# A change to a kernel

A Trainium2 kernel in raw Bass. Each change is traced through the code before it is run; then its result is given, and at the end why.

## The inputs

From the reference program:

~~~python
kernel_name = 'mk_adaln_d1_jaxref_r2_789f65'
~~~

The reference program's inputs, by name, type and shape:

~~~text
L0_attn_x: float32 [4, 2048, 512]
L0_attn_W_in: float32 [512, 1024]
L0_attn_conv_w: float32 [512, 1, 3]
L0_attn_W_B: float32 [512, 16]
L0_attn_W_C: float32 [512, 16]
L0_attn_W_delta: float32 [512, 512]
L0_attn_delta_base: float32 [512]
L0_attn_W_tau: float32 [512, 512]
L0_attn_A_log: float32 [512, 16]
L0_attn_W_out: float32 [512, 512]
L0_ffn_gate_W: float32 [512, 8]
L0_ffn_W1: float32 [8, 512, 256]
L0_ffn_b1: float32 [8, 256]
L0_ffn_W2: float32 [8, 256, 512]
L0_ffn_b2: float32 [8, 512]
L0_ffn_Ws1: float32 [512, 256]
L0_ffn_bs1: float32 [256]
L0_ffn_Ws2: float32 [256, 512]
L0_ffn_bs2: float32 [512]
L0_ffn_route_scale: float32 []
L0_c: float32 [4, 512]
L0_wmod: float32 [512, 3072]
~~~

## The kernel

This version passes the check below. Parts that the changes do not touch are left out, as marked.

~~~python
from contextlib import ExitStack
import numpy as np
import concourse.bass as bass
from concourse import mybir
ALU = mybir.AluOpType
ACT = mybir.ActivationFunctionType
F32 = mybir.dt.float32
BF16 = mybir.dt.bfloat16
AX_X = mybir.AxisListType.X
P = 128
BANK = 512
LN_EPS = 1e-5
# ... lines 13 to 21 stand in the diff
    T = BANK
    TPB = T // P
    TB = 2 * T
    NQ = NB * L // T
    NK = NQ // 2
    NU = NK * G
    NC = NU * N
    QPB = L // T
    E = gate_W.shape[1]
    EX = E + 1
    HID = W1.shape[3]
    HT = HID // P
    MODS = wmod.shape[1] // D
    M_SA, M_CA, M_GA, M_SB, M_CB, M_GB = range(6)
    WIN = 2 * N
    BROW = 64
    AW = 3 * G
    AWB = 3
    HB = 6
# ... lines 41 to 54 left out
    u_d = dram("u_rows", [NK, G, P, TB])
# ... lines 56 to 59 left out
    with ExitStack() as ctx:
        ctx.enter_context(nc.allow_non_contiguous_dma(reason="tables and slices of blocks"))
        def sb(name, shape, dt=F32):
            return ctx.enter_context(nc.sbuf_tensor(name, shape, dt))
        def sem(name):
            return ctx.enter_context(nc.semaphore(name))
        def ge(eng, s, value):
            if value > 0:
                eng.wait_ge(s, value)
        ps = ctx.enter_context(nc.psum_tensor("ps", [P, 8, BANK], F32))
        JOB_BANK, JOB_BANKS, X_BANK = 0, 4, 4
# ... lines 71 to 76 left out
        coef = sb("coef", [P, N, G])
# ... lines 78 to 87 stand in the diff
        rs_sb = sb("rs_sb", [P, 1])
        wbc_sb = sb("wbc_sb", [P, G, 2 * N])
# ... lines 90 to 103 stand in the diff
        hT = sb("hT", [P, G * T])
        uu = sb("uu", [P, G, T])
# ... lines 106 to 109 left out
        rstdA = sb("rstdA", [P, TPB, 2])
# ... lines 111 to 117 stand in the diff
        statsF = sb("statsF", [P, TPB, 6])
# ... lines 119 to 125 stand in the diff
            return ap.rearrange("p a b -> p (a b)")
        bct = bc_sb[0:2 * N, 0:T]
        b_parts = bc_sb[2 * N:3 * N, :].bitcast(BF16).rearrange("n (j t) -> n j t", j=3)
        gT = bc_sb[0:EX, 0:T]
        fold_b2g = w2r[0:EX, 0, 0, :]
# ... lines 131 to 143 stand in the diff
        wdT = flat(x1[:]).rearrange("p (k n) -> p k n", k=G)
        wtau = flat(xn[:]).rearrange("p (k n) -> p k n", k=G)
# ... lines 146 to 158 left out
        NH = 2 * NQ
# ... lines 160 to 163 left out
        ld, ld_pads, ld_val = sem("setup_loads"), sem("halo_tokens_loaded"), sem("val_weights_loaded")
        silu_done, a_done, mod_mm, wdt_mm, base_mm, mod_t = (
            sem("silu_done"), sem("a_done"), sem("mod_mm"), sem("wdt_mm"), sem("base_mm"), sem("mod_columns"))
# ... lines 167 to 173 stand in the diff
                kp = "(k p) n -> p k n"
                sp.dma_start(cs, cT.rearrange(kp, p=P)).then_inc(ld_c, 16)
# ... lines 176 to 188 left out
                sp.dma_start(wval, W_val).then_inc(ld_val, 16)
# ... lines 190 to 196 stand in the diff
                sp.dma_start(rs_sb[:], route_scale.partition_broadcast(P)).then_inc(ld, 16)
                sp.dma_start(wbc_sb[:], W_BC.rearrange(kp, p=P)).then_inc(ld, 16)
# ... lines 199 to 259 left out
            def _(dve):
                v = nc.vector
                count = [0]
                def done(ins):
                    count[0] += 1
                    ins.then_inc(setup_v, 1)
# ... lines 266 to 283 left out
                for i in range(2):
                    done(v.tensor_scalar(signs[0:NB, i, :], signs[0:NB, i, :], -1.0, None, ALU.add))
                    done(v.tensor_scalar(mags[0:NB, i, :], mags[0:NB, i, :], 0.25, None, ALU.max))
                dve.wait_ge(setup_v, 14)
# ... lines 288 to 294 stand in the diff
                done(v.tensor_scalar(inv_kappa[:], absA, 1.0 / DA_EPS, None, ALU.mult))
                done(v.reciprocal(coef[:], absA))
# ... lines 297 to 326 left out
                for side in range(2):
                    done(v.tensor_tensor(vhalo[:, :, side * NQ:(side + 1) * NQ],
                                         ps[:, 6, 0:G * NH].rearrange("p (g i) -> p g i", g=G)[:, :, side * NQ:(side + 1) * NQ],
                                         tapc[:, 2 * side, :].unsqueeze(2).broadcast_to([P, G, NQ]), ALU.mult))
                dve.wait_ge(setup_v, count[0])
# ... lines 332 to 339 stand in the diff
        thinv_done, hC_done = sem("tanh_times_inverse_done"), sem("hC_done")
        B_ready, uB_done, p1_done, pw_done, bu_done, scan_done = (
            sem("B_ready"), sem("uB_done"), sem("abar_plus_1_done"), sem("weighted_done"), sem("bu_done"), sem("scan_done"))
# ... lines 343 to 356 stand in the diff
        h_ld, gy_ld, wo_ld, b2_ld, g_st = (
            sem("h_loaded"), sem("gated_y_loaded"), sem("w_out_loaded"), sem("b2_loaded"), sem("gates_stored"))
# ... lines 359 to 362 left out
        mm_out, mm_t2, mm_log, mm_gT, mm_w1, mm_w2 = (
            sem("mm_out"), sem("mm_t2"), sem("mm_log"), sem("mm_gT"), sem("mm_w1"), sem("mm_w2"))
        ev_out, ev_t2, ev_log, ev_gT, ev_w1, ev_w2 = (
            sem("ev_out"), sem("ev_t2"), sem("ev_log"), sem("ev_gT"), sem("ev_w1"), sem("ev_w2"))
        f_dga, f_stat, f_sqrt, f_rstd, f_xn, f_top, f_gates, gelu_done, gated_hid = (
            sem("f_diagonal"), sem("f_stats"), sem("f_sqrt"), sem("f_rstd"), sem("f_normalized"), sem("f_top_steps"),
            sem("f_gates"), sem("gelu_done"), sem("gated_hidden"))
        NF = 6
        NS = len(stage)
# ... lines 372 to 379 left out
        def has(q):
            return 0 <= q < NQ
# ... lines 382 to 389 left out
        def adds(c):
            return (N - 1) * (c // N) + c % N
# ... lines 392 to 396 left out
        def sync_slot(sp, H, r):
# ... lines 398 to 436 left out
            if 0 <= c + 1 < NC:
# ... lines 438 to 441 left out
                sp.dma_start(Cb[:, (c + 1) % 2, :], c_d[k, n, :].partition_broadcast(P)).then_inc(C_ld[(c + 1) % 2], 16)
            def load_unit(u):
                k, g = divmod(u, G)
                if g == 0:
                    sp.wait_ge(st_delta, 64 * k + 48)
                if g == 2:
                    sp.wait_ge(st_delta, 64 * (k + 1))
                ge(sp, abar_done, N * (u - 1))
# ... lines 450 to 463 stand in the diff
                ge(sp, B_ready, G * N * (k - 1))
# ... lines 465 to 521 left out
            half = slice((qa % 2) * T, (qa % 2 + 1) * T)
            if r == 11:
# ... lines 524 to 534 stand in the diff
                load_w1(qf, r - 12)
            if r == 16 and has(qf):
                sp.wait_ge(ev_gT, qf + 1)
# ... lines 538 to 551 stand in the diff
            if r == 24:
# ... lines 553 to 594 left out
        def act_window(act, H, w):
# ... lines 596 to 619 left out
            def take_t(q, gs):
                if has(q):
                    ge(act, st_delta, 32 * q)
                    for g in gs:
                        act.wait_ge(mm_t, G * q + g + 1)
                        s.activation(hTv[:, g, :], ps[:, bank_of["t", q, g], :], ACT.Identity,
                                     bias=col(q // QPB, M_SA, g), scale=col(q // QPB, M_CA, g)).then_inc(ev_t, 1)
            def take_gate(q, ms):
                if has(q):
                    for m in ms:
                        act.wait_ge(mm_gate, G * q + m + 1)
                        s.activation(xa[:, m, :], ps[:, bank_of["gate", q, m], :], ACT.Identity).then_inc(ev_gate, 1)
# ... lines 632 to 645 stand in the diff
                    act.wait_ge(ev_gate, G * (q + 1))
                    s.activation(xa[:], xa[:], ACT.Silu).then_inc(silu_g, 1)
# ... lines 648 to 670 stand in the diff
                        act.wait_ge(mm_t2, G * q + g + 1)
                        s.activation(hf[:, g, :], ps[:, bank_of["t2", q, g], :], ACT.Identity,
                                     bias=col(q // QPB, M_SB, g), scale=col(q // QPB, M_CB, g)).then_inc(ev_t2, 1)
            def take_w1(q, e):
                if has(q):
# ... lines 676 to 694 stand in the diff
            def at(place):
                if w % 4 == 1 and place in ("logs", 0):
# ... lines 697 to 709 left out
                if w == 2:
                    if place == "squared":
                        take_gate(qa, (2, 3))
                    if place == "half logs" and has(qf):
                        act.wait_ge(f_stat, (TPB + 1) * (qf + 1))
# ... lines 715 to 737 stand in the diff
                        take_w1(qf, 1)
                if w == 4:
# ... lines 740 to 746 stand in the diff
                    if place == 3:
                        take_w1(qf, 4)
                if w == 5:
                    if place == "start":
                        take_w1(qf, 5)
                    if place == "logs":
                        gelu(qf, 1)
                if w == 6:
                    if place == "start":
# ... lines 756 to 792 left out
        def pe_jobs(H, r):
            qa, qn, qf, qp = H + 2, H + 3, H - 2, H - 3
            table = {
                0: [("val", qa, 2), ("val", qa, 3)],
# ... lines 797 to 806 stand in the diff
                30: [("w2", qf, 7)], 31: [("val", qn, 0), ("val", qn, 1)],
            }
# ... lines 809 to 820 stand in the diff
        bank_of, before, last, held = {}, {}, [None] * JOB_BANKS, [-1000 - i for i in range(JOB_BANKS)]
        for H in WINDOWS:
# ... lines 823 to 827 left out
        def taken(j):
            kind, q, i = j
            if kind == "t":
                return ev_t, G * q + i + 1
            if kind == "gate":
                return ev_gate, G * q + i + 1
            if kind == "val":
# ... lines 835 to 840 stand in the diff
                return ev_out, TPB * q + i + 1
# ... lines 842 to 848 stand in the diff
                return ev_w1, HT * EX * q + i + 1
            return ev_w2, 12 * q + i + 1
        def pe_slot(pe, H, r):
# ... lines 852 to 856 left out
            def job(j):
# ... lines 858 to 929 left out
                elif kind == "w2":
# ... lines 931 to 939 left out
                    if grp == 2:
# ... lines 941 to 947 stand in the diff
# ... lines 948 to 952 left out
                for half in range(2):
                    mm = t.matmul(ps[:, X_BANK + 2 * ((c + 1) % 2) + half, :], pick[lo:lo + 3 * N, n:n + 1].broadcast_to([3 * N, P]),
# ... lines 955 to 961 stand in the diff
            qa, qn, qf, qp = H + 2, H + 3, H - 2, H - 3
            def X(c):
                return flat(ps[:, X_BANK + 2 * (c % 2):X_BANK + 2 * (c % 2) + 2, :])
            def times_u(c):
# ... lines 966 to 973 stand in the diff
                    dve.wait_ge(uB_done, c + 1)
                    v.scalar_tensor_tensor(X(c), abar[:, c % 4, :], 1.0, X(c), ALU.add, ALU.mult).then_inc(p1_done, 1)
# ... lines 976 to 982 left out
            def times_ratio(c):
                if 0 <= c < NC:
                    u = unit(c)
                    dve.wait_ge(pw_done, c + 1)
                    v.scalar_tensor_tensor(X(c), nrd[:, u % 2, :], inv_kappa[:, c % N, u % G:u % G + 1], X(c), ALU.add,
                                           ALU.mult).then_inc(bu_done, 1)
            def scan(c):
# ... lines 990 to 999 stand in the diff
                    v.bn_stats(st[:, tt, :], src[:, tt, :]).then_inc(sm, 1)
                dve.wait_ge(sm, base_ + TPB)
                for tt in range(TPB):
                    ins = v.bn_aggr(mom[:, tt, :], st[:, tt, :])
                ins.then_inc(sm, 1)
            def rstd_of(rstd, mom, sm, i):
# ... lines 1006 to 1054 stand in the diff
                    n = [5 * q]
                    def step(ins):
                        n[0] += 1
                        ins.then_inc(b_split, 1)
                        dve.wait_ge(b_split, n[0])
                    dve.wait_ge(ev_bc, q + 1)
                    ge(dve, st_b, 16 * q)
                    for j in range(3):
                        step(v.tensor_copy(b_parts[:, j, :], o))
                        if j < 2:
# ... lines 1065 to 1100 stand in the diff
                if r == 26 and has(qn):
                    dve.wait_ge(a_sqrt, qn + 1)
# ... lines 1103 to 1105 left out
            def late():
# ... lines 1107 to 1110 left out
                for tt in {5: (0,), 6: (1,), 7: (2, 3)}.get(r, ()):
                    if has(qf):
                        dve.wait_ge(x1_ld[tt], 16 * (qf + 1))
                    add_x1("out", qf, 4 * qf + tt, mm_out, ev_out)
# ... lines 1115 to 1127 stand in the diff
                if r == 15 and has(qf):
                    dve.wait_ge(mm_gT, qf + 1)
                    ge(dve, st_c, 16 * min(qa + 1, NQ))
# ... lines 1131 to 1137 stand in the diff
                if r == 22 and has(qn):
                    dve.wait_ge(ax_ld, 16 * (qn + 1))
                    stats_of(xa, statsA, momA, a_stat, qn * (TPB + 1))
                if r in (28, 29, 30, 31):
                    add_x1("w2", qf, 12 * qf + 4 + r - 28, mm_w2, ev_w2)
# ... lines 1143 to 1149 left out
        def pool_slot(pool, H, r):
            gp_ = nc.gpsimd
            c = WIN * H + r
            qa, qn, qf, qp = H + 2, H + 3, H - 2, H - 3
            def times_C(c):
                if 0 <= c < NC:
                    u = unit(c)
# ... lines 1157 to 1173 stand in the diff
                    pool.wait_ge(inv_done, c + 1)
                    pool.wait_ge(th_done, c + 1)
                    gp_.tensor_tensor(inv[:, c % 6, :], inv[:, c % 6, :], th[:, c % 2, :], ALU.mult).then_inc(thinv_done, 1)
            def normalize(dst, src, rstd, done):
                for tt in range(TPB):
                    ins = gp_.tensor_scalar(dst[:, tt, :], src[:, tt, :], rstd[:, tt, 0:1], rstd[:, tt, 1:2], ALU.mult, ALU.add)
                ins.then_inc(done, 1)
            def gating(q, p):
                if has(q):
# ... lines 1183 to 1195 stand in the diff
                        pool.wait_ge(nr_exp, u + 1)
                        ge(pool, gy_st, 16 * (u - 1))
                        gp_.tensor_tensor(gy[:], delta[:, u % 2, :], nrd[:, u % 2, :], ALU.mult).then_inc(nr_product, 1)
                    if place == 1:
                        pool.wait_ge(nr_product, u + 1)
                        gp_.tensor_scalar(gy[:], gy[:], 1.0, -2.0, ALU.mult, ALU.add).then_inc(nr_minus, 1)
# ... lines 1202 to 1207 stand in the diff
                newton(c // N + 1, r - 7)
            if r in (25, 26, 27):
                newton(c // N + 1, r - 25)
# ... lines 1211 to 1218 stand in the diff
                gating(qf, r - 19)
# ... lines 1220 to 1267 left out
def kernel(**inputs):
# ... lines 1269 to 1273 left out
    NB, L, D = a["L0_attn_x"].shape
    E, _, H = a["L0_ffn_W1"].shape
    G = D // 128
# ... lines 1277 to 1282 left out
    laid = {
# ... lines 1284 to 1300 left out
        "wmod": a["L0_wmod"],
# ... lines 1302 to 1308 stand in the diff
    for name, arr in laid.items():
# ... lines 1310 to 1316 left out
~~~

## The check

Each version is built for the chip and then run in the instruction-level simulator with its race detector on. The run must end, and the outputs must be finite and agree with the reference within bounds. A version can fail by a data race, a semaphore race, a deadlock, NaN or inf, wrong values, a read of memory that it has not written, or a refusal by the build. The simulator fills memory that was never written with NaN and refuses most reads of bytes that still belong to an earlier tile.

## Change 1, to the kernel above

~~~diff
--- before.py
+++ after.py
@@ -13,9 +13,10 @@
 DA_EPS = float(np.float32(1e-6))
 DELTA_HI = 1e18
 INV_GUARD = 1e-18
-Y_CAP = 1e18
+Y_CAP = 1e9
+NO_SCORE = 3e38
 def adaln_mamba_moe(nc, x, W_val, W_gate, taps, W_BC, W_deltaT, delta_base, W_tau, A_log, W_out, gate_W, W1, b1, W2, b2,
-                    route_scale, cT, wmod, ident, onehot, earlier, out):
+                    route_scale, cT, wmod, ident, onehot, out):
     NB, L, D = x.shape
     G = D // P
     N = A_log.shape[1]
@@ -78,10 +79,10 @@
         delta_lo = sb("delta_lo", [P, G])
         tau_bias = sb("tau_bias", [P, G])
         consts = sb("consts", [P, 2])
+        minus_one = sb("minus_one", [P, 1])
         modc = sb("modc", [P, MODS * G, NB])
         tapc = sb("tapc", [P, 3, G])
         vhalo = sb("vhalo", [P, G, 2 * NQ])
-        low = sb("low", [P, E, E])
         b1_sb = sb("b1_sb", [P, EX * HT])
         b2g = sb("b2g", [EX, D])
         gw_sb = sb("gw_sb", [P, G, E])
@@ -90,14 +91,14 @@
         dga = sb("dga", [P, G, P])
         delta = sb("delta", [P, 2, TB])
         nrd = sb("nrd", [P, 2, TB])
-        us = sb("us", [P, TB])
+        us = sb("us", [P, 2, TB])
         gy = sb("gy", [P, TB])
         Cb = sb("Cb", [P, 2, TB])
         Brow = sb("Brow", [BROW + 3 * N, TB], BF16)
         inv = sb("inv", [P, 6, TB])
         th = sb("th", [P, 2, TB])
         abar = sb("abar", [P, 4, TB])
-        hs = sb("hs", [P, 2, TB])
+        hs = sb("hs", [P, 3, TB])
         ysum = sb("ysum", [P, TB])
         carry = sb("carry", [P, G, N])
         xa = sb("xa", [P, TPB, D])
@@ -111,7 +112,7 @@
         x1 = sb("x1", [P, TPB, D])
         xn = sb("xn", [P, TPB, D])
         hf = sb("hf", [P, G, T])
-        hid = sb("hid", [P, HB, HT, T])
+        hid = sb("hid", [P, HB - 2, HT, T])
         w1r = sb("w1r", [P, 2, G, HID])
         w2r = sb("w2r", [P, 3, HT, D])
         gbc = sb("gbc", [P, 2, T])
@@ -119,7 +120,9 @@
         momF = sb("momF", [P, TPB, 2])
         rstdF = sb("rstdF", [P, TPB, 2])
         sco = sb("sco", [P, TPB, E])
-        rank = sb("rank", [P, TPB, E])
+        best = sb("best", [P, TPB, E])
+        taken2 = sb("taken2", [P, TPB, E])
+        rest = sb("rest", [P, TPB, E])
         gates = sb("gates", [P, TPB, EX])
         gsum = sb("gsum", [P, TPB])
         def flat(ap):
@@ -131,13 +134,13 @@
         hTv = hT[:].rearrange("p (g t) -> p g t", g=G)
         gyin = flat(xn[:]).rearrange("p (g t) -> p g t", g=G)
         wout = w1r[:].rearrange("p e k h -> p (e k h)").rearrange("p (k d) -> p k d", k=G)
-        xnf = flat(xn[:])
         pre, lnw, tt1 = hTv, xa[:], uu[:]
-        above = xnf[:, 0:TPB * E * E].rearrange("p (t e f) -> p t e f", t=TPB, e=E)
-        ties = xnf[:, TPB * E * E:2 * TPB * E * E].rearrange("p (t e f) -> p t e f", t=TPB, e=E)
         hidf = hid[:].rearrange("p s h t -> p (s h t)")
         stage = [x1[:], hf[:], hidf[:, 0:4 * T].rearrange("p (g t) -> p g t", g=4),
                  hidf[:, 4 * T:8 * T].rearrange("p (g t) -> p g t", g=4)]
+        def hidden(p):
+            i = p % HB
+            return xn[:, 2 * (i - 3):2 * (i - 3) + 2, :] if i in (3, 4) else hid[:, i if i < 3 else 3]
         def col(b, m, g):
             return modc[:, m * G + g, b:b + 1]
         wmod_h = [inv[:].rearrange("p s t -> p (s t)")[:, 0:2 * G * D], abar[:].rearrange("p s t -> p (s t)"), hidf[:, 0:2 * G * D]]
@@ -167,7 +170,7 @@
         setup_v, rows_v, wdt_ev, st_rows, halo_val = (
             sem("setup_vector"), sem("rows_done"), sem("wdt_evicted"), sem("rows_stored"), sem("halo_val"))
         halo_c, halo_v, halo_sq, halo_mm = sem("halo_eps"), sem("halo_steps"), sem("halo_sqrt"), sem("halo_transposed")
-        LOADS = 10
+        LOADS = 9
         with nc.Block() as block:
             @block.sync
             def _(sp):
@@ -190,7 +193,6 @@
                 sp.dma_start(tapc[:], taps.rearrange("(j g p) -> p j g", j=3, p=P)).then_inc(ld, 16)
                 sp.dma_start(pick[0:3 * N, :], onehot).then_inc(ld, 16)
                 sp.dma_start(pick[BROW:BROW + 3 * N, :], onehot).then_inc(ld, 16)
-                sp.dma_start(flat(low[:]), earlier.partition_broadcast(P)).then_inc(ld, 16)
                 sp.dma_start(b1_sb[:], b1.rearrange("(k p) -> p k", p=P)).then_inc(ld, 16)
                 sp.dma_start(b2g[:], b2).then_inc(ld, 16)
                 sp.dma_start(gw_sb[:], gate_W.rearrange(kp, p=P)).then_inc(ld, 16)
@@ -288,7 +290,9 @@
                 v.tensor_tensor(mrow[0:NB, M_GB, :], signs[0:NB, 1, :], mags[0:NB, 1, :], ALU.mult).then_inc(rows_v, 1)
                 v.tensor_tensor(mrow[0:NB, M_GA, :], signs[0:NB, 0, :], mags[0:NB, 0, :], ALU.mult).then_inc(rows_v, 1)
                 done(v.memset(consts[:, 1:2], INV_GUARD))
+                done(v.memset(minus_one[:], -1.0))
                 done(v.memset(gates[:, :, E:EX], 1.0))
+                done(v.memset(taken2[:, :, 2:E], NO_SCORE))
                 dve.wait_ge(a_done, 1)
                 done(v.tensor_scalar(negA[:], absA, -1.0, None, ALU.mult))
                 done(v.tensor_scalar(halfA[:], absA, 0.5, None, ALU.mult))
@@ -332,8 +336,9 @@
         u_ld = [sem("unit_loaded_0"), sem("unit_loaded_1")]
         C_ld = [sem("C_loaded_0"), sem("C_loaded_1")]
         B_ld = [sem("B_loaded_0"), sem("B_loaded_1")]
-        us_ld, nr_ln, nr_exp, nr_product, nr_minus, nrd_done = (
-            sem("u_loaded"), sem("nrd_ln"), sem("nrd_exp"), sem("nrd_product"), sem("nrd_minus"), sem("nrd_done"))
+        nr_ln, nr_exp, nr_product, nr_minus, nrd_done = (
+            sem("nrd_ln"), sem("nrd_exp"), sem("nrd_product"), sem("nrd_minus"), sem("nrd_done"))
+        us_ld = [sem("u_loaded_0"), sem("u_loaded_1")]
         gate_ld, gy_st = sem("gate_loaded"), sem("gated_y_stored")
         sq_done, ln_done, inv_done, th_done, abar_done = (
             sem("square_done"), sem("ln_done"), sem("inverse_done"), sem("tanh_done"), sem("abar_done"))
@@ -343,14 +348,13 @@
         y_added, y_gated, carry_done = sem("y_added"), sem("y_gated"), sem("carry_done")
         ax_ld, a_stat, a_sqrt, a_rstd, a_xn = (
             sem("a_x_loaded"), sem("a_stats"), sem("a_sqrt"), sem("a_rstd"), sem("a_normalized"))
-        tap_left, conv_done, conv_edges, b_split = (
-            sem("tap_left"), sem("conv_done"), sem("conv_edges"), sem("b_split"))
+        tap_left, conv_done, b_split = sem("tap_left"), sem("conv_done"), sem("b_split")
         aw_ld = [sem(f"a_weight_{i}_loaded") for i in range(AWB)]
         mm_t, mm_gate, mm_val, mm_p, mm_bc = sem("mm_t"), sem("mm_gate"), sem("mm_val"), sem("mm_p"), sem("mm_bc")
         ev_t, ev_gate, ev_val, ev_p, ev_bc = sem("ev_t"), sem("ev_gate"), sem("ev_val"), sem("ev_p"), sem("ev_bc")
         silu_u, silu_g = sem("silu_u"), sem("silu_gate")
-        a_abs, a_exp, a_t, a_corr, a_ln, a_log1p, a_sum, delta_done = (
-            sem("a_abs"), sem("a_exp"), sem("a_rounded"), sem("a_correction"), sem("a_ln"), sem("a_log1p"), sem("a_softplus"),
+        a_abs, a_exp, a_w, a_t, a_corr, a_ln, a_log1p, delta_done = (
+            sem("a_abs"), sem("a_exp"), sem("a_one_plus"), sem("a_rounded"), sem("a_correction"), sem("a_ln"), sem("a_log1p"),
             sem("delta_done"))
         st_gate, st_c, st_b, st_h, st_delta, st_u = (
             sem("gate_stored"), sem("c_stored"), sem("b_stored"), sem("h_stored"), sem("delta_stored"), sem("u_stored"))
@@ -450,14 +454,14 @@
                 sp.dma_start(delta[:, u % 2, :], delta_d[k, g]).then_inc(u_ld[u % 2], 16)
             if r in (1, 17) and 0 <= c // N + 1 < NU and (c // N + 1) % G:
                 load_unit(c // N + 1)
-            if r == 18 and H % 2 and 0 <= (H + 1) // 2 < NK:
+            if r == 20 and H % 2 and 0 <= (H + 1) // 2 < NK:
                 load_unit(G * ((H + 1) // 2))
-            if r in (14, 30) and 0 <= c // N + 1 < NU:
+            if r in (0, 16) and 0 <= c // N + 1 < NU:
                 u = c // N + 1
                 if u % G == 0:
                     sp.wait_ge(st_u, 32 * (u // G + 1))
-                ge(sp, uB_done, N * u)
-                sp.dma_start(us[:], u_d[u // G, u % G]).then_inc(us_ld, 16)
+                ge(sp, uB_done, N * (u - 1))
+                sp.dma_start(us[:, u % 2, :], u_d[u // G, u % G]).then_inc(us_ld[u % 2], 16)
             if r == 24 and H % 2 and 0 <= (H + 1) // 2 < NK:
                 k = (H + 1) // 2
                 sp.wait_ge(st_b, 16 * (2 * k + 2))
@@ -524,11 +528,11 @@
                 load_aw(qn, 0)
                 load_aw(qn, 1)
                 load_aw(qn, 2)
-            if r == 12:
+            if r == 11:
                 if has(qa):
                     sp.wait_ge(ev_bc, qa + 1)
                     sp.dma_start(c_d[qa // 2, :, half], bct[N:2 * N, :]).then_inc(st_c, 16)
-            if r == 14 and has(qa):
+            if r == 13 and has(qa):
                 sp.wait_ge(b_split, 5 * (qa + 1))
                 sp.dma_start(b_d[qa // 2, :, :, half].rearrange("j n t -> n j t"), b_parts).then_inc(st_b, 16)
             if r in (14, 15, 16, 17, 18, 19):
@@ -538,14 +542,14 @@
                 sp.dma_start(g_d[qf], gT).then_inc(g_st, 16)
                 load_gate_row(qf, 0)
                 load_gate_row(qf, 1)
-            if r in (16, 19) and has(qa):
-                gp = r // 19
-                sp.wait_ge(delta_done, 2 * qa + gp + 1)
+            if r in (17, 18) and has(qa):
+                gp = r - 17
+                sp.wait_ge(delta_done, G * qa + 2 * gp + 2)
                 store_half(delta_d, qa, 2 * gp, 2 * gp + 2, pre[:, 2 * gp:2 * gp + 2, :]).then_inc(st_delta, 16)
             if r in (18, 19, 22, 23, 24):
                 load_gate_row(qf, {18: 2, 19: 3, 22: 4, 23: 5, 24: 6}[r])
             if r == 20 and has(qn):
-                ge(sp, delta_done, 2 * qn)
+                ge(sp, delta_done, G * qn)
                 sp.dma_start(xa[:], x_flat[qn * T:(qn + 1) * T, :].rearrange("(t p) d -> p t d", p=P)).then_inc(ax_ld, 16)
             if r == 23:
                 load_w2(qf, 1)
@@ -632,14 +636,17 @@
             def take_val(q, ms):
                 if has(q):
                     ge(act, st_u, 16 * q)
-                    ge(act, a_log1p, 2 * q)
                     for m in ms:
                         act.wait_ge(mm_val, G * q + m + 1)
-                        s.activation(uu[:, m, :], ps[:, bank_of["val", q, m], :], ACT.Identity,
-                                     scale=tapc[:, 1, m:m + 1]).then_inc(ev_val, 1)
+                        o, middle = ps[:, bank_of["val", q, m], :], tapc[:, 1, m:m + 1]
+                        s.activation(uu[:, m, 1:T - 1], o[:, 1:T - 1], ACT.Identity, scale=middle).then_inc(ev_val, 1)
+                        s.activation(uu[:, m, 0:1], o[:, 0:1], ACT.Identity, scale=middle,
+                                     bias=vhalo[:, m, q:q + 1]).then_inc(ev_val, 1)
+                        s.activation(uu[:, m, T - 1:T], o[:, T - 1:T], ACT.Identity, scale=middle,
+                                     bias=vhalo[:, m, NQ + q:NQ + q + 1]).then_inc(ev_val, 1)
             def silu_of_u(q):
                 if has(q):
-                    act.wait_ge(conv_edges, q + 1)
+                    act.wait_ge(conv_done, G * (q + 1))
                     s.activation(uu[:], uu[:], ACT.Silu).then_inc(silu_u, 1)
             def silu_of_gate(q):
                 if has(q):
@@ -648,23 +655,31 @@
             def take_p(q, gs):
                 if has(q):
                     act.wait_ge(st_h, 16 * (q + 1))
+                    act.wait_ge(st_gate, 16 * (q + 1))
                     for g in gs:
                         act.wait_ge(mm_p, G * q + g + 1)
-                        s.activation(pre[:, g, :], ps[:, bank_of["p", q, g], :], ACT.Identity,
-                                     bias=tau_bias[:, g:g + 1]).then_inc(ev_p, 1)
+                        o = ps[:, bank_of["p", q, g], :]
+                        s.activation(lnw[:, g, :], o, ACT.Abs, bias=tau_bias[:, g:g + 1]).then_inc(a_abs, 1)
+                        s.activation(pre[:, g, :], o, ACT.Relu, bias=tau_bias[:, g:g + 1]).then_inc(ev_p, 1)
             def softplus_exp(q, gp):
                 if has(q):
                     part = slice(2 * gp, 2 * gp + 2)
-                    act.wait_ge(ev_p, G * q + 2 * gp + 2)
-                    act.wait_ge(st_gate, 16 * (q + 1))
-                    s.activation(lnw[:, part, :], pre[:, part, :], ACT.Abs).then_inc(a_abs, 1)
-                    act.wait_ge(a_abs, 2 * q + gp + 1)
+                    act.wait_ge(a_abs, G * q + 2 * gp + 2)
                     s.activation(lnw[:, part, :], lnw[:, part, :], ACT.Exp, scale=-1.0).then_inc(a_exp, 1)
+                    act.wait_ge(a_exp, 2 * q + gp + 1)
+                    act.wait_ge(st_u, 16 * (q + 1))
+                    act.wait_ge(mm_bc, q + 1)
+                    s.activation(tt1[:, part, :], lnw[:, part, :], ACT.Identity, bias=1.0).then_inc(a_w, 1)
+                    act.wait_ge(a_w, 2 * q + gp + 1)
+                    s.activation(tt1[:, part, :], tt1[:, part, :], ACT.Identity, bias=minus_one[:, 0:1]).then_inc(a_t, 1)
             def softplus_ln(q, gp):
                 if has(q):
-                    part = slice(2 * gp, 2 * gp + 2)
                     act.wait_ge(a_corr, 2 * q + gp + 1)
-                    s.activation(lnw[:, part, :], lnw[:, part, :], ACT.Ln, bias=1.0).then_inc(a_ln, 1)
+                    for g in (2 * gp, 2 * gp + 1):
+                        if before["lp", q, g] is not None:
+                            sm, value = taken(before["lp", q, g])
+                            act.wait_ge(sm, value)
+                        s.activation(ps[:, bank_of["lp", q, g], :], lnw[:, g, :], ACT.Ln, bias=1.0).then_inc(a_ln, 1)
             def take_t2(q, gs):
                 if has(q):
                     for g in gs:
@@ -676,19 +691,19 @@
                     ge(act, mm_w2, hid_free(q, e))
                     for h in range(HT):
                         act.wait_ge(mm_w1, HT * (EX * q + e) + h + 1)
-                        s.activation(hid[:, e % HB, h, :], ps[:, bank_of["w1", q, HT * e + h], :], ACT.Identity,
+                        s.activation(hidden(e)[:, h, :], ps[:, bank_of["w1", q, HT * e + h], :], ACT.Identity,
                                      bias=b1_sb[:, EXPERTS[e] * HT + h:EXPERTS[e] * HT + h + 1]).then_inc(ev_w1, 1)
             def gelu(q, grp):
                 if has(q):
                     act.wait_ge(ev_w1, HT * (EX * q + GROUPS[grp][-1] + 1))
                     for e in GROUPS[grp]:
-                        s.activation(hid[:, e % HB], hid[:, e % HB], ACT.Gelu).then_inc(gelu_done, 1)
+                        s.activation(hidden(e), hidden(e), ACT.Gelu).then_inc(gelu_done, 1)
             def inverse_delta(u, place):
                 if 0 <= u < NU:
                     if place == "logs":
                         act.wait_ge(u_ld[u % 2], 16 * (u // 2 + 1))
                         ge(act, scan_done, N * (u - 1))
-                        s.activation(nrd[:, u % 2, :], delta[:, u % 2, :], ACT.Ln).then_inc(nr_ln, 1)
+                        s.activation(nrd[:, u % 2, :], delta[:, u % 2, :], ACT.Ln, bias=delta_lo[:, u % G:u % G + 1]).then_inc(nr_ln, 1)
                     else:
                         act.wait_ge(nr_ln, u + 1)
                         s.activation(nrd[:, u % 2, :], nrd[:, u % 2, :], ACT.Exp, scale=-1.0).then_inc(nr_exp, 1)
@@ -715,23 +730,21 @@
                         s.activation(rstdF[:, :, 0], momF[:, :, 1], ACT.Sqrt, bias=consts[:, 0:1]).then_inc(f_sqrt, 1)
                     if place == "logs":
                         silu_of_gate(qa)
-                    if place == 0:
+                    if place == 2:
                         take_p(qa, (0, 1))
-                    if place == 1:
+                    if place == 3:
                         take_p(qa, (2, 3))
-                    if place == 2:
-                        softplus_exp(qa, 0)
-                    if place == 3:
                         take_t2(qf, (0, 1))
                 if w == 3:
                     if place == "start":
                         take_t2(qf, (2, 3))
+                    if place == 0:
+                        softplus_exp(qa, 0)
                         softplus_exp(qa, 1)
-                    if place == "logs":
-                        softplus_ln(qa, 0)
-                    if place == 0 and has(qf):
-                        act.wait_ge(mm_log, qf + 1)
-                        s.activation(flat(sco[:]), ps[:, bank_of["log", qf, 0], 0:TPB * E], ACT.Sigmoid).then_inc(ev_log, 1)
+                        if has(qf):
+                            act.wait_ge(mm_log, qf + 1)
+                            s.activation(ps[:, bank_of["log", qf, 0], 0:TPB * E], ps[:, bank_of["log", qf, 0], 0:TPB * E],
+                                         ACT.Sigmoid).then_inc(ev_log, 1)
                     if place == 1:
                         take_w1(qf, 0)
                     if place == 2:
@@ -740,7 +753,9 @@
                     if place == "half squared":
                         take_w1(qf, 2)
                         gelu(qf, 0)
-                    if place == "half logs":
+                    if place == "squared":
+                        softplus_ln(qa, 0)
+                    if place == "logs":
                         softplus_ln(qa, 1)
                     if place == 0:
                         take_w1(qf, 3)
@@ -797,10 +812,11 @@
                 1: [("w2", qp, 8)], 2: [("w2", qp, 9)], 3: [("w2", qp, 10)], 4: [("w2", qp, 11)],
                 5: [("out", qf, 0), ("out", qf, 1)], 6: [("out", qf, 2), ("out", qf, 3)],
                 7: [("gate", qa, 0), ("gate", qa, 1)], 8: [("gate", qa, 2), ("gate", qa, 3)],
-                9: [("p", qa, 0), ("p", qa, 1)], 10: [("p", qa, 2), ("p", qa, 3)], 11: [("t2", qf, g) for g in range(G)], 12: [("bc", qa, 0)],
-                13: [("log", qf, 0), ("w1", qf, 0)], 14: [("w1", qf, 1), ("w1", qf, 2)],
-                15: [("gT", qf, 0), ("w1", qf, 3), ("w1", qf, 4)], 16: [("w1", qf, 5), ("w1", qf, 6)],
-                17: [("w1", qf, 7)], 18: [("w1", qf, 8), ("w1", qf, 9)], 19: [("w1", qf, 10)],
+                9: [("bc", qa, 0), ("p", qa, 0)], 10: [("p", qa, 1), ("p", qa, 2)], 11: [("p", qa, 3), ("t2", qf, 0), ("t2", qf, 1)],
+                12: [("t2", qf, 2), ("t2", qf, 3)], 13: [("log", qf, 0), ("w1", qf, 0)], 14: [("w1", qf, 1), ("w1", qf, 2)],
+                15: [("gT", qf, 0), ("w1", qf, 3), ("w1", qf, 4)],
+                16: [("lp", qa, 0), ("lp", qa, 1), ("w1", qf, 5), ("w1", qf, 6)],
+                17: [("lp", qa, 2), ("lp", qa, 3), ("w1", qf, 7)], 18: [("w1", qf, 8), ("w1", qf, 9)], 19: [("w1", qf, 10)],
                 20: [("w1", qf, 11), ("w2", qf, 0)], 21: [("w2", qf, 1)], 22: [("w2", qf, 2)], 23: [("w2", qf, 3)],
                 24: [("w1", qf, 12), ("w1", qf, 13)], 25: [("w1", qf, 14), ("w1", qf, 15)], 26: [("w1", qf, 16), ("w1", qf, 17)],
                 27: [("w2", qf, 4)], 28: [("w2", qf, 5), ("t", qn, 0), ("t", qn, 1)], 29: [("w2", qf, 6), ("t", qn, 2), ("t", qn, 3)],
@@ -809,12 +825,13 @@
             return [j for j in table.get(r, []) if has(j[1])]
         def bank_held_to(j, at):
             kind, q, i = j
-            start = {"t": WIN * (q - 3), "val": WIN * (q - 2), "gate": WIN * (q - 2), "p": WIN * (q - 2), "bc": WIN * (q - 2)}.get(
+            start = {"t": WIN * (q - 3), "val": WIN * (q - 2), "gate": WIN * (q - 2), "p": WIN * (q - 2), "bc": WIN * (q - 2),
+                     "lp": WIN * (q - 2)}.get(
                 kind, WIN * (q + 2))
             if kind in ("w2", "out"):
                 return at + 1.95
-            held = {"t": (29, 29, 30, 30), "val": (1.5, 2.5, 3.5, 3.9), "gate": (8.3, 8.4, 9.5, 9.6), "p": (10.9, 11, 11.4, 11.5),
-                    "bc": (14,), "t2": (12, 12.1, 12.6, 12.7), "log": (13.8,), "gT": (15.9,),
+            held = {"t": (29, 29, 30, 30), "val": (1.5, 2.5, 3.5, 3.9), "gate": (8.3, 8.4, 9.5, 9.6), "p": (10.9, 11, 11.7, 11.8),
+                    "bc": (12.95,), "t2": (12, 12.1, 12.6, 12.7), "log": (14.9,), "gT": (15.9,), "lp": (16.9, 16.95, 17.9, 17.95),
                     "w1": (14.4, 14.5, 15.4, 15.5, 16.5, 16.6, 18, 18.1, 19.3, 19.4, 20.9, 21, 25.3, 25.4, 25.8, 25.9,
                            26.5, 26.6)}[kind]
             return start + held[i]
@@ -835,6 +852,8 @@
                 return conv_done, G * q + i + 1
             if kind == "p":
                 return ev_p, G * q + i + 1
+            if kind == "lp":
+                return delta_done, G * q + i + 1
             if kind == "bc":
                 return b_split, 5 * (q + 1)
             if kind == "out":
@@ -842,7 +861,7 @@
             if kind == "t2":
                 return ev_t2, G * q + i + 1
             if kind == "log":
-                return ev_log, q + 1
+                return f_gates, q + 1
             if kind == "gT":
                 return ev_gT, q + 1
             if kind == "w1":
@@ -941,7 +960,7 @@
                         t.matmul(o, gT[:, tt * P:(tt + 1) * P], b2g[:], start=True, stop=False)
                     for e in GROUPS[grp]:
                         for h in range(HT):
-                            mm = t.matmul(o, hid[:, e % HB, h, tt * P:(tt + 1) * P], w2r[:, e % 3, h, :],
+                            mm = t.matmul(o, hidden(e)[:, h, tt * P:(tt + 1) * P], w2r[:, e % 3, h, :],
                                           start=(grp < 2 and e % 3 == 0 and h == 0), stop=(e % 3 == 2 and h == HT - 1))
                     mm.then_inc(mm_w2, 1)
             if 0 <= c + 1 < NC:
@@ -955,7 +974,8 @@
                                   Brow[lo:lo + 3 * N, half * T:(half + 1) * T], start=True, stop=True)
                 mm.then_inc(B_ready, 1)
             for j in pe_jobs(H, r):
-                job(j)
+                if j[0] != "lp":
+                    job(j)
         def dve_slot(dve, H, r):
             v = nc.vector
             c = WIN * H + r
@@ -966,8 +986,8 @@
                 if 0 <= c < NC:
                     u = unit(c)
                     dve.wait_ge(B_ready, c + 1)
-                    dve.wait_ge(us_ld, 16 * (u + 1))
-                    v.tensor_tensor(X(c), X(c), us[:], ALU.mult).then_inc(uB_done, 1)
+                    dve.wait_ge(us_ld[u % 2], 16 * (u // 2 + 1))
+                    v.tensor_tensor(X(c), X(c), us[:, u % 2, :], ALU.mult).then_inc(uB_done, 1)
             def times_abar(c):
                 if 0 <= c < NC:
                     dve.wait_ge(abar_done, c + 1)
@@ -990,10 +1010,10 @@
                 if 0 <= c < NC:
                     u = unit(c)
                     dve.wait_ge(bu_done, c + 1)
-                    if c >= 2:
-                        dve.wait_ge(y_added, adds(c - 1 if (c - 2) % N == 0 else c - 2))
+                    if c >= 3:
+                        dve.wait_ge(y_added, adds(c - 2 if (c - 3) % N == 0 else c - 3))
                     first = (u // G) % (L // TB) == 0
-                    v.tensor_tensor_scan(hs[:, c % 2, :], abar[:, c % 4, :], X(c),
+                    v.tensor_tensor_scan(hs[:, c % 3, :], abar[:, c % 4, :], X(c),
                                          0.0 if first else carry[:, u % G, c % N:c % N + 1], ALU.mult, ALU.add).then_inc(scan_done, 1)
             def stats_of(src, st, mom, sm, base_):
                 for tt in range(TPB):
@@ -1006,49 +1026,32 @@
                 v.reciprocal(rstd[:, :, 0], rstd[:, :, 0]).then_inc(sm, 1)
                 dve.wait_ge(sm, 2 * i + 1)
                 v.scalar_tensor_tensor(rstd[:, :, 1], mom[:, :, 0], -1.0, rstd[:, :, 0], ALU.mult, ALU.mult).then_inc(sm, 1)
-            def gate_y(u):
-                if 0 <= u < NU:
-                    dve.wait_ge(y_added, (N - 1) * (u + 1))
-                    dve.wait_ge(gate_ld, 16 * (u + 1))
-                    v.tensor_tensor(gy[:], ysum[:], gy[:], ALU.mult).then_inc(y_gated, 1)
             def add_x1(kind, q, i, done, taken_):
                 if has(q):
                     dve.wait_ge(done, i + 1)
                     j = i - (4 if kind == "out" else 12) * q
                     v.tensor_tensor(x1[:, j % TPB, :], ps[:, bank_of[kind, q, j], :], x1[:, j % TPB, :], ALU.add).then_inc(taken_, 1)
-            def rounded(q, gp):
-                if has(q):
-                    part = slice(2 * gp, 2 * gp + 2)
-                    dve.wait_ge(a_exp, 2 * q + gp + 1)
-                    dve.wait_ge(st_u, 16 * (q + 1))
-                    dve.wait_ge(mm_bc, q + 1)
-                    v.tensor_scalar(tt1[:, part, :], lnw[:, part, :], 1.0, -1.0, ALU.add, ALU.add).then_inc(a_t, 1)
             def softplus(q, gp):
                 if has(q):
-                    part = slice(2 * gp, 2 * gp + 2)
-                    dve.wait_ge(a_ln, 2 * q + gp + 1)
-                    v.tensor_tensor(lnw[:, part, :], lnw[:, part, :], tt1[:, part, :], ALU.subtract).then_inc(a_log1p, 1)
-                    dve.wait_ge(a_log1p, 2 * q + gp + 1)
-                    v.scalar_tensor_tensor(pre[:, part, :], pre[:, part, :], 0.0, lnw[:, part, :], ALU.max, ALU.add).then_inc(a_sum, 1)
-                    dve.wait_ge(a_sum, 2 * q + gp + 1)
+                    dve.wait_ge(a_corr, 2 * q + gp + 1)
                     for g in (2 * gp, 2 * gp + 1):
-                        ins = v.tensor_scalar(pre[:, g, :], pre[:, g, :], delta_lo[:, g:g + 1], DELTA_HI, ALU.max, ALU.min)
-                    ins.then_inc(delta_done, 1)
+                        o = ps[:, bank_of["lp", q, g], :]
+                        dve.wait_ge(a_ln, G * q + g + 1)
+                        v.tensor_tensor(o, o, tt1[:, g, :], ALU.subtract).then_inc(a_log1p, 1)
+                    for g in (2 * gp, 2 * gp + 1):
+                        dve.wait_ge(a_log1p, G * q + g + 1)
+                        v.scalar_tensor_tensor(pre[:, g, :], pre[:, g, :], DELTA_HI, ps[:, bank_of["lp", q, g], :], ALU.min,
+                                               ALU.add).then_inc(delta_done, 1)
             def convolve(q, m):
                 if has(q):
                     i = G * q + m + 1
                     o = ps[:, bank_of["val", q, m], :]
-                    dve.wait_ge(ev_val, i)
+                    dve.wait_ge(ev_val, 3 * i)
                     v.scalar_tensor_tensor(uu[:, m, 1:T], o[:, 0:T - 1], tapc[:, 0, m:m + 1], uu[:, m, 1:T], ALU.mult,
                                            ALU.add).then_inc(tap_left, 1)
                     dve.wait_ge(tap_left, i)
                     v.scalar_tensor_tensor(uu[:, m, 0:T - 1], o[:, 1:T], tapc[:, 2, m:m + 1], uu[:, m, 0:T - 1], ALU.mult,
                                            ALU.add).then_inc(conv_done, 1)
-                    if m == G - 1:
-                        dve.wait_ge(conv_done, i)
-                        v.tensor_tensor(uu[:, :, 0:1], uu[:, :, 0:1], vhalo[:, :, q:q + 1], ALU.add)
-                        v.tensor_tensor(uu[:, :, T - 1:T], uu[:, :, T - 1:T], vhalo[:, :, NQ + q:NQ + q + 1],
-                                        ALU.add).then_inc(conv_edges, 1)
             def split_b(q):
                 if has(q):
                     o = ps[0:N, bank_of["bc", q, 0], :]
@@ -1065,36 +1068,32 @@
                             step(v.tensor_tensor(o, o, b_parts[:, j, :], ALU.subtract))
             def top_two(q):
                 n = [0]
-                def step(ins):
+                def step(ins, wait=True):
                     n[0] += 1
                     ins.then_inc(f_top, 1)
-                    dve.wait_ge(f_top, q * 8 + n[0])
+                    if wait:
+                        dve.wait_ge(f_top, q * 13 + n[0])
+                score = ps[:, bank_of["log", q, 0], 0:TPB * E].rearrange("p (t e) -> p t e", t=TPB)
                 dve.wait_ge(ev_log, q + 1)
                 ge(dve, mm_gT, q)
-                step(v.tensor_scalar(sco[:], sco[:], rs_sb[:, 0:1], None, ALU.mult))
-                other = sco[:].unsqueeze(2).broadcast_to([P, TPB, E, E])
-                mine = sco[:].unsqueeze(3).broadcast_to([P, TPB, E, E])
-                v.tensor_tensor(above, other, mine, ALU.is_gt)
-                step(v.tensor_tensor(ties, other, mine, ALU.is_equal))
-                step(v.tensor_tensor(ties, ties, low[:].unsqueeze(1).broadcast_to([P, TPB, E, E]), ALU.mult))
-                step(v.tensor_tensor(above, above, ties, ALU.add))
-                step(v.tensor_reduce(rank[:], above, AX_X, ALU.add))
-                step(v.scalar_tensor_tensor(gates[:, :, 0:E], rank[:], 1.5, sco[:], ALU.is_lt, ALU.mult))
-                step(v.tensor_reduce(gsum[:], gates[:, :, 0:E], AX_X, ALU.add))
+                step(v.tensor_scalar(sco[:], score, rs_sb[:, 0:1], None, ALU.mult))
+                for tt in range(TPB):
+                    step(v.max(best[:, tt, :], sco[:, tt, :]), tt == TPB - 1)
+                step(v.tensor_reduce(taken2[:, :, 0:2], best[:, :, 0:2].unsqueeze(3), AX_X, ALU.add))
+                for tt in range(TPB):
+                    step(v.match_replace(rest[:, tt, :], taken2[:, tt, :], sco[:, tt, :], 0.0), tt == TPB - 1)
+                step(v.scalar_tensor_tensor(score, score, rs_sb[:, 0:1], rest[:], ALU.mult, ALU.subtract))
+                step(v.tensor_reduce(gsum[:], score, AX_X, ALU.add))
                 step(v.reciprocal(gsum[:], gsum[:]))
-                assert n[0] == 8
-                v.tensor_tensor(gates[:, :, 0:E], gates[:, :, 0:E], gsum[:].unsqueeze(2).broadcast_to([P, TPB, E]),
+                assert n[0] == 13
+                v.tensor_tensor(gates[:, :, 0:E], score, gsum[:].unsqueeze(2).broadcast_to([P, TPB, E]),
                                 ALU.mult).then_inc(f_gates, 1)
             def early():
-                if r in (1, 17):
-                    gate_y(c // N - 1)
                 if r == 4 and has(qf) and qf % QPB == 0:
                     ge(dve, mm_out, TPB * qf)
                     for g in range(G):
                         ins = v.tensor_scalar(dga[:, g, :], identity[:], col(qf // QPB, M_GA, g), None, ALU.mult)
                     ins.then_inc(f_dga, 1)
-                if r in (13, 14):
-                    rounded(qa, r - 13)
                 if r == 10 and has(qf):
                     dve.wait_ge(f_sqrt, qf + 1)
                     rstd_of(rstdF, momF, f_rstd, qf)
@@ -1115,13 +1114,13 @@
                 if r == 8 and has(qf):
                     dve.wait_ge(ev_out, TPB * (qf + 1))
                     stats_of(x1, statsF, momF, f_stat, qf * (TPB + 1))
-                if r == 12 and has(qa):
+                if r == 11 and has(qa):
                     dve.wait_ge(mm_bc, qa + 1)
                     ge(dve, st_c, 16 * qa)
                     ge(dve, mm_w2, 12 * qf)
                     ge(dve, g_st, 16 * qf)
                     v.tensor_copy(bct, ps[0:2 * N, bank_of["bc", qa, 0], :]).then_inc(ev_bc, 1)
-                if r == 13:
+                if r == 12:
                     split_b(qa)
                 if r == 14 and has(qf):
                     top_two(qf)
@@ -1131,7 +1130,7 @@
                     v.tensor_copy(gT, ps[0:EX, bank_of["gT", qf, 0], :]).then_inc(ev_gT, 1)
                 if r == 16:
                     softplus(qa, 0)
-                if r == 19:
+                if r == 17:
                     softplus(qa, 1)
                 if r in (21, 22, 23, 24):
                     add_x1("w2", qf, 12 * qf + r - 21, mm_w2, ev_w2)
@@ -1157,17 +1156,21 @@
                     pool.wait_ge(scan_done, c + 1)
                     pool.wait_ge(C_ld[c % 2], 16 * (c // 2 + 1))
                     if (u // G) % (L // TB) + 1 < L // TB:
-                        gp_.tensor_copy(carry[:, u % G, c % N:c % N + 1], hs[:, c % 2, TB - 1:TB]).then_inc(carry_done, 1)
+                        gp_.tensor_copy(carry[:, u % G, c % N:c % N + 1], hs[:, c % 3, TB - 1:TB]).then_inc(carry_done, 1)
                         pool.wait_ge(carry_done, carries(c))
-                    gp_.tensor_tensor(hs[:, c % 2, :], hs[:, c % 2, :], Cb[:, c % 2, :], ALU.mult).then_inc(hC_done, 1)
+                    gp_.tensor_tensor(hs[:, c % 3, :], hs[:, c % 3, :], Cb[:, c % 2, :], ALU.mult).then_inc(hC_done, 1)
                     if c % N:
                         pool.wait_ge(hC_done, c + 1)
                         if c % N == 1:
                             ge(pool, y_gated, u)
                         else:
                             pool.wait_ge(y_added, adds(c - 1))
-                        gp_.tensor_tensor(ysum[:], hs[:, 1 - c % 2, :] if c % N == 1 else ysum[:], hs[:, c % 2, :],
+                        gp_.tensor_tensor(ysum[:], hs[:, (c - 1) % 3, :] if c % N == 1 else ysum[:], hs[:, c % 3, :],
                                           ALU.add).then_inc(y_added, 1)
+                    if c % N == N - 1:
+                        pool.wait_ge(gate_ld, 16 * (u + 1))
+                        pool.wait_ge(y_added, adds(c))
+                        gp_.tensor_tensor(gy[:], ysum[:], gy[:], ALU.mult).then_inc(y_gated, 1)
             def weight(c):
                 if 0 <= c < NC:
                     u = unit(c)
@@ -1183,13 +1186,8 @@
                     e = EXPERTS[p]
                     pool.wait_ge(gelu_done, EX * q + p + 1)
                     pool.wait_ge(gb_ld[e % 2], 16 * (4 * q + e // 2 + 1))
-                    gp_.tensor_tensor(hid[:, p % HB], hid[:, p % HB], gbc[:, e % 2, :].unsqueeze(1).broadcast_to([P, HT, T]),
+                    gp_.tensor_tensor(hidden(p), hidden(p), gbc[:, e % 2, :].unsqueeze(1).broadcast_to([P, HT, T]),
                                       ALU.mult).then_inc(gated_hid, 1)
-            def correction(q, gp):
-                if has(q):
-                    part = slice(2 * gp, 2 * gp + 2)
-                    pool.wait_ge(a_t, 2 * q + gp + 1)
-                    gp_.tensor_tensor(tt1[:, part, :], tt1[:, part, :], lnw[:, part, :], ALU.subtract).then_inc(a_corr, 1)
             def newton(u, place):
                 if 0 <= u < NU:
                     if place == 0:
@@ -1202,6 +1200,11 @@
                     if place == 2:
                         pool.wait_ge(nr_minus, u + 1)
                         gp_.tensor_tensor(nrd[:, u % 2, :], nrd[:, u % 2, :], gy[:], ALU.mult).then_inc(nrd_done, 1)
+            def correction(q, gp):
+                if has(q):
+                    part = slice(2 * gp, 2 * gp + 2)
+                    pool.wait_ge(a_t, 2 * q + gp + 1)
+                    gp_.tensor_tensor(tt1[:, part, :], tt1[:, part, :], lnw[:, part, :], ALU.subtract).then_inc(a_corr, 1)
             times_C(c - 1)
             weight(c + 2)
             if r in (7, 8, 9):
@@ -1211,8 +1214,8 @@
             if r == 10 and has(qf):
                 pool.wait_ge(f_rstd, 2 * qf + 2)
                 normalize(xn, x1, rstdF, f_xn)
-            if r in (13, 14):
-                correction(qa, r - 13)
+            if r in (14, 15):
+                correction(qa, r - 14)
             if r in (18, 19):
                 gating(qf, r - 17)
             if r in (22, 23, 24):
@@ -1302,7 +1305,6 @@
         "ident": _np.eye(128, dtype=_np.float32),
         "onehot": _np.tile(_np.eye(a["L0_attn_A_log"].shape[1], dtype=_np.float32), (3, 1)).astype(
             _mybir.dt.np(_mybir.dt.bfloat16)),
-        "earlier": _np.tril(_np.ones((E, E), _np.float32), -1).reshape(E * E),
     }
     nc = _bacc.Bacc("TRN2", target_bir_lowering=False, num_devices=1)
     arrays, args = {}, []
~~~

### Trace

1. The diff, in order.
- Constants: `Y_CAP` becomes 1e9, `NO_SCORE` is new, the `earlier` argument goes.
- SBUF: `minus_one`, `best`, `taken2`, `rest` are new; `low`, `rank` go; `us` gets 2 slots, `hs` 3, `hid` 4.
- Views: `above`/`ties` go; `hidden(p)` puts positions 3 and 4 in `xn`.
- Setup: `LOADS` 9, two memsets.
- Semaphores: `us_ld` pair; `a_w` in, `a_sum` and `conv_edges` out.
- SP: first unit load moves r 18 to 20, u loads to r 0/16, C store to 11, B store to 13, delta stores to 17/18.
- ACT: three-part val eviction, Abs/Relu from PSUM, rounding moved from DVE, Ln into `lp` banks, sigmoid in PSUM, `delta_lo` as Ln bias.
- PE: table reordered, `lp` reserves banks without a matmul.
- DVE: `us`/`hs` indices, softplus from PSUM, no edge fixes, new `top_two`.
- Pool: gates y, three `hs` slots, `correction` at r 14/15.

2. Space and setup. T=512, TB=1024; 18 w1 jobs with 12 w2 jobs give EX=9, HT=2, E=8, TPB=4. `us` and `hs` add 4096 B each; `hid` gives back 2*2*512*4 = 8192 B. `low` (256) and `rank` (128) go, three 128 B score tiles and 4 B come. Net is +4 B before padding. `hidf` has 4096 elements, exactly `8*T` and exactly `2*G*D`, so views fit. One `ld` load is removed and `LOADS` drops by one. The new memsets come after the literal `wait_ge(setup_v, 14)`, so that count is unaffected; later waits use `count[0]`.

3. `us` slots. Is slot u%2 free at load u? Its last reader is unit u-2, finished at `uB_done` = N*(u-1), which is the wait. The consumer waits `us_ld[u % 2]` for 16*(u//2+1): u=0 gives 16, u=1 gives 16, u=2 gives 32. Closed. For u=4k the wait is `32 * (k + 1)` on `st_u`, the full count for both q's.

4. `hs` slots. Scan 3 overwrites slot 0, read by the sum of c=1; the wait is adds(1)=1. Scan 19: c-3=16 starts a unit, the wait is adds(17)=16, the add that reads slot 16%3. Scan 4 waits adds(1). Closed. Pool's gating waits `adds(c)` and `gate_ld`; the next unit's first sum waits `y_gated` at u. Closed.

5. Conv edges. Three increments per m match `dve.wait_ge(ev_val, 3 * i)`. The halo bias is added once at columns 0 and T-1; the later tap writes add onto it. `silu_of_u` waits `conv_done` for all four. The dropped `a_log1p` wait: who now keeps `uu` (also `tt1`) from being overwritten? `take_t(q)` earlier on ACT waits `st_delta` 32*q, hence the q-1 stores, hence `delta_done`, hence the `tt1` reads. Closed.

6. Softplus. `bc` is now ahead of `p` on PE, so `mm_bc` no longer implies that p is done. ACT, however, passes `take_p(qa, (2, 3))` at window place 3, waiting `mm_p` G*q+4, before `softplus_exp` at the next place 0. Closed by that wait. `tt1` is 1+e, then minus one after `a_w`; Pool subtracts `lnw`; DVE computes ln - tt1 in the `lp` bank after `a_ln`, then waits `a_log1p`. Each DVE instruction has one PSUM input. `delta_done` now goes up by 4 per q, and SP waits `G * qa + 2 * gp + 2`, 2 then 4. `lp` waits for the bank's previous holder, and its next holder waits `delta_done`. Closed.

7. Router. Steps with increments: 1+4+1+4+1+1+1 = 13, matching the assert. The four `max` and four `match_replace` calls write separate slices, and the last wait covers all four. `taken2` columns 2 to 7 come from the memset, 0 and 1 from the reduce. score*scale - rest leaves the top two and zeros. The bank is released by `f_gates`. Closed. Any left-out wait on `f_top` cannot be checked.

8. `hidden(3)` and `hidden(4)` in `xn`. w1 writes come after `mm_w1`, and TensorE matmuls complete in program order, so the t2 reads are done. The next load of `gyin` into `xn` has to follow w2 group 1; its wait is in left-out lines and is not judged.

9. The moved unit load. Each q makes two stores on the one semaphore `st_delta`, 16 each, so a pair k makes four: 64k+16, +32, +48, +64. `load_unit` with g==0 has `sp.wait_ge(st_delta, 64 * k + 48)`, meant to say that the third store, q=2k+1 with g 0 and 1, has landed. Before, the third store was issued at r 16, the load at r 18, and the fourth store at r 19: at the wait only three stores existed, so 48 meant all of them. Now `if r in (17, 18) and has(qa)` issues stores three and four, and the load comes at `r == 20`.

10. Numbers for k=1: H=1, qa=3. Before q=3, `st_delta` is at most 96. At r 17 SP waits `delta_done` 14 and issues the g 0-1 store; at r 18 it waits 16 and issues the g 2-3 store. At r 20 the wait is for 112. The total coming is 128. Can the fourth store supply the missing 16? Between the two issues the printed SP lines have no wait for the third's completion: `delta_done` is a DVE increment and says nothing about the DMA. The gate-row loads wait for other things. The Trainium skill's page on DMA bandwidth and descriptors says completion is not FIFO per issuing engine, and that two DMAs in flight sharing one semaphore can fill each other's count. So 112 can be reached by a mix of both stores' increments.

11. Consequence: `sp.dma_start(delta[:, u % 2, :], delta_d[k, g])` for g=0 may read the half of `delta_d` that store three is still writing. One queue does not order a DMA reading what an earlier one writes. The g==2 load waits 64*(k+1), the full count, and is sound. The same setting occurs for every k, since the slots are the same.

12. Weighing. The arithmetic, slots and bank handovers close. The printed fault is the threshold 64k+48 taken while two DMAs that both raise `st_delta` are outstanding: a wait that different increments can meet. The DRAM data race is its consequence, and may be the label if the detector sees the access first. The ambiguous wait itself comes first. The forecast is a semaphore race on `st_delta`.

Verdict before the run: it fails with a semaphore race (chance of passing: 21 in 100).

### Result

The version failed with a semaphore race.

~~~text
SemaphoreRace: SP (I-390) waits for semaphore $189 delta_stored >= 48, which can be met by SP (I-386) (incremented it to 48) and also by SP (I-388) (incremented it to 64): on hardware the wait may pass after either.
~~~

## Trying a fix

Steps 9 to 11 already found it. SP (I-390) is the g == 0 wait of `load_unit` at k=0, `64 * k + 48`; I-386 and I-388 are the stores raising `delta_stored` to 48 and 64, now both issued before r 20. The wait has to count both, `64 * (k + 1)`; its g == 2 twin already does.

~~~diff
--- before.py
+++ after.py
@@ -448,5 +448,5 @@
                 k, g = divmod(u, G)
                 if g == 0:
-                    sp.wait_ge(st_delta, 64 * k + 48)
+                    sp.wait_ge(st_delta, 64 * (k + 1))
                 if g == 2:
                     sp.wait_ge(st_delta, 64 * (k + 1))
~~~

At r 20 every store of pair k has been issued, so 64 * (k + 1) can be met only when all four have landed, and later stores follow this wait on SP. That also orders the DRAM read. The fourth store needs only delta_done 4 per q, asked for at r 18, so no cycle of waits appears and no space or count moves. The remaining risk is a second fault hidden behind the first, such as a left-out wait before `gyin` is loaded into `xn`. Chance of passing: 72 in 100.

The patched version deadlocked.

~~~text
DeadlockException: Deadlock detected!
simulate(): machine quiescent with 45 timeline(s) still parked — deadlock:
  core 0 I-11884: parked on DeviceAcquire { device: Engine { engine: PE, component: WAIT_STAGE }, role: OTHER, parts: DeviceParts { mask: 65535, mode: 0 } }
  core 0 I-11884: parked on SemWait { wait: SyncWait { sync_type: semaphore, id: 150, ant_name: Some("scan_done"), wait_mode: sem_ge_imm, wait_value: Some(18), wait_reg: None }, receive_overhead_ns: 29 }
  core 0 I-11885: parked on DeviceAcquire { device: Engine { engine: PE, component: WAIT_STAGE }, role: OTHER, parts: DeviceParts { mask: 65535, mode: 0 } }
  core 0 I-11887: parked on DeviceAcquire { device: Engine { engine: PE, component: WAIT_STAGE }, role: OTHER, parts: DeviceParts { mask: 65535, mode: 0 } }
[cut]
~~~

### A second try, on top of the first

The semaphore race is gone; a deadlock that it hid now shows. In the message, cut after a few lines, PE waits for `scan_done` 18, so DVE has not scanned chunk 17. That is H=0, past the patched wait of H=-1. At r 16 DVE runs `softplus(qa, 0)`, which waits for `a_ln`, and the change moved that Ln on ACT from w == 3 to "squared" of w == 4. By then ACT has likely squared chunks 20 to 23 into the six `inv` slots; 23 % 6 = 17 % 6, so it waits for DVE to weight chunk 17, behind that softplus. The first Ln has to precede the last of those squares: the first pair goes to "start", the second to "half squared", after `take_w1(qf, 2)`, whose bank it likely inherits. Delaying the DVE steps instead would hold banks longer.

~~~diff
--- before.py
+++ after.py
@@ -754,8 +754,7 @@
                         take_w1(qf, 2)
                         gelu(qf, 0)
-                    if place == "squared":
+                        softplus_ln(qa, 1)
+                    if place == "start":
                         softplus_ln(qa, 0)
-                    if place == "logs":
-                        softplus_ln(qa, 1)
                     if place == 0:
                         take_w1(qf, 3)
~~~

The first Ln needs `a_corr` from Pool at r 14 and earlier bank releases; the second needs r 15 and, where a bank passes from the first pair, `delta_done` of DVE's r 16. None of these needs chunk 17 weighted, so the cycle should open. Counts and program order within `a_ln` stay as they were. The main risk is that the left-out squares or the bank choice differ from what was inferred, or that a later fault was hidden. Chance of passing: 50 in 100.

The patched version passed the check.

With both patches the check passes. That confirms `64 * (k + 1)` and shows that the cycle ran through the placement of the Ln steps; the chain through the `inv` slots rests on left-out lines, a guess that no run isolated, and neither Ln move was tested alone. The g == 0 load now also waits for the g 2-3 store, the g == 2 wait becomes redundant, and the change's two Ln places are given up. Not run on a chip.

## Why change 1 failed

The deciding rule comes from the Trainium skill's page on DMA bandwidth and descriptors: completion is not FIFO per issuing engine, and two DMAs in flight on one semaphore can fill each other's count. In the kernel before, the load at r 18 stood between the stores at r 16 and r 19, so its threshold needed every store issued by then. A chip can load the g == 0 rows of `delta_d` before the third store has landed, a real hazard; not run on a chip.

The second fault was a deadlock that the first one hid. An engine whose next step waits for another engine must not hold, later in its own order, the step that the other engine needs first. DVE takes `softplus(qa, 0)` at r 16, and ACT's `softplus_ln(qa, 0)` stood after "half squared". The passing run fits that the first Ln came too late in ACT's order; which ACT wait closed the cycle is in left-out lines, with the reuse of an `inv` slot the likely one.

The trace in hindsight. The forecast of the semaphore race was right. Steps 9 and 10 decided it, and step 10's numbers for k = 1 recount correctly: 96 before, 112 waited for, 128 in all.

Step 6 called the softplus handovers closed. It followed the semaphores of the data, but did not set the new places of `softplus_ln` in ACT's order against DVE's r 16 and r 17, and that is where the deadlock lay. Part of that order is in left-out lines, so the printed code alone could raise the question but not settle it.

Step 5 leaned on the order of `take_t` and `take_val`, whose calls are partly left out. Step 8 left the reload of `xn` open, and step 10's remark on gate-row waits rests on unprinted lines. The patched version leaves the `xn` views alone and passed, with no race reported there. The DRAM race of step 12 has the same cause as the ambiguous wait, and the full-count wait removes it.

To carry over. When DMA stores or the load that waits for them move in issue order, list every DMA on that semaphore that is not ordered after the wait: a threshold that leaves one of them out can be met by a mix of their increments, unless the one left out is also ordered after the completion of those that are counted. When a step moves within one engine's order, also check what that engine must wait for before reaching it, against what its consumer does only afterwards.
